# A change to a kernel

A Trainium2 kernel in raw Bass. Each change is traced through the code before it is run; then its result is given, and at the end why.

## The inputs

From the reference program:

~~~python
kernel_name = 'mk_dlrm_tower_d1_rec_r8_184d38'
~~~

The reference program's inputs, by name, type and shape:

~~~text
dense_ctx: float32 [1024, 16]
ids: int32 [1024, 39]
tbl_0: float32 [1000, 16]
tbl_1: float32 [1000, 16]
tbl_2: float32 [1250, 16]
tbl_3: float32 [125000, 16]
tbl_4: float32 [1000, 16]
tbl_5: float32 [125000, 16]
tbl_6: float32 [12500, 16]
tbl_7: float32 [1250, 16]
tbl_8: float32 [125000, 16]
tbl_9: float32 [1000, 16]
tbl_10: float32 [1250, 16]
tbl_11: float32 [12500, 16]
tbl_12: float32 [12500, 16]
tbl_13: float32 [125000, 16]
tbl_14: float32 [12500, 16]
tbl_15: float32 [12500, 16]
tbl_16: float32 [1250, 16]
tbl_17: float32 [1250, 16]
tbl_18: float32 [1000, 16]
tbl_19: float32 [1250, 16]
tbl_20: float32 [12500, 16]
tbl_21: float32 [12500, 16]
tbl_22: float32 [1250, 16]
tbl_23: float32 [12500, 16]
tbl_24: float32 [1250, 16]
tbl_25: float32 [1000, 16]
tbl_26: float32 [1000, 16]
tbl_27: float32 [125000, 16]
tbl_28: float32 [125000, 16]
tbl_29: float32 [125000, 16]
tbl_30: float32 [1000, 16]
tbl_31: float32 [12500, 16]
tbl_32: float32 [125000, 16]
tbl_33: float32 [12500, 16]
tbl_34: float32 [1250, 16]
tbl_35: float32 [125000, 16]
tbl_36: float32 [12500, 16]
tbl_37: float32 [125000, 16]
tbl_38: float32 [1250, 16]
W_top1: float32 [272, 512]
b_top1: float32 [512]
W_top2: float32 [512, 256]
b_top2: float32 [256]
W_top3: float32 [256, 1]
L0_rec_W0: float32 [1521, 128]
L0_rec_W1: float32 [2496, 128]
L0_rec_W2: float32 [2496, 128]
L0_rec_b0: float32 [128]
L0_rec_b1: float32 [128]
L0_rec_b2: float32 [128]
~~~

## The kernel

This version passes the check below. Lines that stand in the diff are not repeated here, as marked.

~~~python
from contextlib import ExitStack
import numpy as np
# ... lines 3 to 8 stand in the diff
ACT = mybir.ActivationFunctionType
AX = mybir.AxisListType
P = 128
FIELDS = 39
FP = 40
D = 16
XGF = 72
# ... lines 16 to 21 stand in the diff
H = 64
QI, QN = 5, 8
RJ, RN = 4, 16
PAIR_TILES = QI * RJ
ROT, ROWS0 = 3, 3 * FP
# ... lines 27 to 40 stand in the diff
        def sb(name, shape, dt=F32):
            return ctx.enter_context(nc.sbuf_tensor(name, shape, dt))
        def ps(name, shape):
            return ctx.enter_context(nc.psum_tensor(name, shape, F32))
        def sem(name):
# ... lines 46 to 53 stand in the diff
        wt3 = sb("wt3", [P, T2])
        bias = sb("bias", [P, 3])
        bt1 = sb("bt1", [P, T1])
# ... lines 57 to 87 stand in the diff
        ids_loaded = sem("ids_loaded")
# ... lines 89 to 103 stand in the diff
        h1_ready = sem("h1_ready")
        mlp2_done = sem("mlp2_done")
        h2_ready = sem("h2_ready")
        mlp3_done = sem("mlp3_done")
# ... lines 108 to 177 stand in the diff
                pool.dma_start(ids[:], io["ids"][g]).then_inc(ids_loaded, 16)
            def gather():
                for f in range(FIELDS):
                    nc.gpsimd.indirect_dma_start(
                        xg[:, f, :], None, tables[f],
                        bass.IndirectOffsetOnAxis(ids[:, f:f + 1].bitcast(U32), 0)).then_inc(gathered, 16)
            load_ids(0)
            nc.gpsimd.memset(ident[:], 0.0).then_inc(ident_zeroed, 1)
            nc.gpsimd.memset(xg[:, FIELDS:, :], 0.0).then_inc(pad_zeroed, 1)
            pool.wait_ge(ident_zeroed, 1)
            nc.gpsimd.affine_select(out=ident[:], in_=ident[:], compare_op=ALU.not_equal, fill=1.0, base=0,
                                    pattern=[[-1, P]], channel_multiplier=1).then_inc(ident_made, 1)
            pool.wait_ge(ids_loaded, 16)
            with pool.Fori(0, GROUPS - 1) as g:
                gather()
                pool.wait_ge(gathered, 16 * FIELDS * (g + 1))
                load_ids(g + 1)
                pool.wait_ge(x_transposed, K * (g + 1))
                pool.wait_ge(ids_loaded, 16 * (g + 2))
# ... lines 197 to 294 stand in the diff
            def mlp2(g):
                pe.wait_ge(h1_ready, g + 1)
                for t in range(T2):
                    for s in range(T1):
                        last = nc.tensor.matmul(h2_ps[:, t, :], wt2[:, s, t * P:(t + 1) * P], h1[:, s, :],
                                                start=(s == 0), stop=(s == T1 - 1))
                last.then_inc(mlp2_done, 1)
            def mlp3(g):
                pe.wait_ge(h2_ready, g + 1)
                for s in range(T2):
# ... lines 305 to 373 stand in the diff
                    last = nc.scalar.activation(h1[:, t, :], h1_ps[:, t, :], ACT.Relu, bias=bt1[:, t:t + 1])
                last.then_inc(h1_ready, 1)
            def mlp2(g):
                act.wait_ge(mlp2_done, g + 1)
                for t in range(T2):
                    last = nc.scalar.activation(h2[:, t, :], h2_ps[:, t, :], ACT.Relu, bias=bt2[:, t:t + 1])
                last.then_inc(h2_ready, 1)
# ... lines 381 to 411 stand in the diff
    Wp[:FIELDS, :FIELDS] = W.reshape(FIELDS, FIELDS, S)
    ab, ba = np.zeros((2, ROWS0, sum(TILES0), S), W.dtype)
    t = 0
    for u, tiles in enumerate(TILES0):
        for v in range(4 - tiles, 4):
            for c in range(ROT):
                for f in range(FP):
                    a, b = (f + FAR * u) % FP, (f + ROT * v + c) % FP
                    ab[FP * c + f, t] = Wp[a, b]
                    if (a - b) % FP not in (0, FP // 2):
                        ba[FP * c + f, t] = Wp[b, a]
            t += 1
    return ab, ba
def tile_rows12(W, maps):
    Wp = np.zeros((QN * QI, H, S), W.dtype)
    Wp[:FIELDS] = W.reshape(FIELDS, H, S)[:, :, maps]
    return Wp.reshape(QN, QI, RN, RJ, S).transpose(2, 0, 1, 3, 4).reshape(P, PAIR_TILES, S)
def kernel(**inputs):
    import concourse.bacc as bacc
    from concourse.bass_utils import run_bass_kernel_spmd
    a = {name: np.asarray(v) for name, v in inputs.items()}
    direct_first = np.r_[H:S, 0:H]
    w0a, w0b = tile_rows0(a["L0_rec_W0"])
    top1 = a["W_top1"]
    arrays = {
        "ids": a["ids"].reshape(GROUPS, P, FIELDS),
        "w0a": w0a, "w0b": w0b,
        "w1": tile_rows12(a["L0_rec_W1"], direct_first),
        "w2": tile_rows12(a["L0_rec_W2"], np.arange(S)),
        "wt1": np.stack([np.concatenate([top1[H:S], top1[0:H]]), top1[S:2 * S]], axis=1),
        "wt1d": top1[2 * S:],
        "wt2": a["W_top2"].reshape(T1, P, M2).transpose(1, 0, 2),
        "wt3": a["W_top3"].reshape(T2, P).T,
        "bias": np.stack([a["L0_rec_b0"], a["L0_rec_b1"][direct_first], a["L0_rec_b2"]], axis=1),
        "bt1": a["b_top1"].reshape(T1, P).T,
        "bt2": a["b_top2"].reshape(T2, P).T,
        "dense": a["dense_ctx"].T,
    }
    arrays |= {f"tbl_{f}": a[f"tbl_{f}"] for f in range(FIELDS)}
    arrays = {name: np.ascontiguousarray(v) for name, v in arrays.items()}
    nc = bacc.Bacc("TRN2", target_bir_lowering=False, num_devices=1)
    io = {name: nc.dram_tensor("in_" + name, v.shape, mybir.dt.from_np(v.dtype), kind="ExternalInput").ap()
          for name, v in arrays.items()}
    io["out"] = nc.dram_tensor("out_y", (1, BATCH), F32, kind="ExternalOutput").ap()
    build(nc, io, [io[f"tbl_{f}"] for f in range(FIELDS)])
    r = run_bass_kernel_spmd(nc, [{"in_" + name: v for name, v in arrays.items()}], core_ids=[0])
    return r.results[0]["out_y"].reshape(BATCH, 1)
~~~

## The check

Each version is built for the chip and then run in the instruction-level simulator with its race detector on. The run must end, and the outputs must be finite and agree with the reference within bounds. A version can fail by a data race, a semaphore race, a deadlock, NaN or inf, wrong values, a read of memory that it has not written, or a refusal by the build. The simulator fills memory that was never written with NaN and refuses most reads of bytes that still belong to an earlier tile. The race detector takes semaphore waits and drains, with what follows from them, as order. Queue order serves between TensorE's matmuls and transposes, except in the row-tile case below; on another engine it does not order a compute instruction's write after an earlier compute instruction's read, whatever the distance. It also counts as data races, when nothing orders them, two engines on one PSUM bank and 32-partition quadrant, reads included; two matmuls from different row tiles of one tiling mode into one bank and quadrant; and two Pool instructions in which different Q7 cores both read or both write the same 16 partitions, the cores being counted from each operand's start partition. A wait on an engine's compute instruction covers its earlier compute instructions. Most reads of SBUF or PSUM bytes last written under another tensor's name are refused, padding included.

## Change 1, to the kernel above

~~~diff
--- before.py
+++ after.py
@@ -3,6 +3,7 @@
 import concourse.bass as bass
 from concourse import mybir
 F32 = mybir.dt.float32
+F32R = mybir.dt.float32r
 I32 = mybir.dt.int32
 U32 = mybir.dt.uint32
 ALU = mybir.AluOpType
@@ -16,6 +17,7 @@
 BATCH = 1024
 GROUPS = BATCH // P
 K = 4
+CHUNKS = GROUPS * K
 DK = D // K
 N = DK * P
 S = 128
@@ -27,14 +29,36 @@
 FAR = 23
 TILES0 = (4, 3)
 DOUBLE = 2 * FP
-RING = 4
-SLOTS0 = 2 * K
-SLOTS12 = QI * K
-SLOTS = SLOTS0 + 2 * SLOTS12
-ACCS = 3 * K
 M1, M2 = 512, 256
 T1, T2 = M1 // P, M2 // P
 DENSE = 16
+SPLIT_OPS = ((0,), (0, 1), (0, 1))
+PLAIN_OPS = ((1,), (2, 3, 4), (2, 3, 4))
+ORDER = ((1, 0), (2, 0, 3, 1, 4), (2, 0, 3, 1, 4))
+PLAIN_RING, SPLIT_RING, ACC_RING = 4, 2, 4
+SPLIT_TILE = (0, 4, 12)
+SPLIT_TILES = 20
+class Chunk:
+    def __init__(self, g, k, first=None):
+        self.g, self.k = g, k
+        self.c = K * g + k
+        self.edge = self.c if isinstance(self.c, int) else None
+        self.like = Chunk(first, k) if first is not None else self
+def count_before(sizes, layer, chunk):
+    a, b, c = sizes
+    step = chunk.c + layer - 2
+    if chunk.edge is None or 0 <= chunk.edge + layer - 2 <= CHUNKS - 3:
+        return 2 * a + b + (a + b + c) * step + (0, a, a + b)[layer]
+    if step < 0:
+        return (step + 2) * a + (0, a, 0)[layer]
+    full = 2 * a + b + (a + b + c) * (CHUNKS - 2)
+    return full + (step - (CHUNKS - 2)) * (b + c) + (0, 0, b if step == CHUNKS - 2 else 0)[layer]
+def plain_no(layer, chunk, op):
+    return count_before([len(x) for x in PLAIN_OPS], layer, chunk) + PLAIN_OPS[layer].index(op)
+def split_no(layer, chunk, op):
+    return count_before([len(x) for x in SPLIT_OPS], layer, chunk) + SPLIT_OPS[layer].index(op)
+def acc_no(layer, chunk):
+    return count_before([1, 1, 1], layer, chunk)
 def build(nc, io, tables):
     ctx = ExitStack()
     with ctx:
@@ -46,8 +70,9 @@
             return ctx.enter_context(nc.semaphore(name))
         x_rows = nc.dram_tensor("x_rows", (GROUPS, K, DOUBLE, N), F32).ap()
         h_rows = [nc.dram_tensor(f"h{n}_rows", (GROUPS, K, H, N), F32).ap() for n in (1, 2)]
-        w0 = sb("w0", [ROWS0, sum(TILES0), S])
-        w12 = [sb(f"w{n}", [P, PAIR_TILES, S]) for n in (1, 2)]
+        wp0 = sb("wp0", [ROWS0, TILES0[1], S])
+        wp12 = [sb(f"wp{n}", [P, RJ * len(PLAIN_OPS[n]), S]) for n in (1, 2)]
+        ws = sb("ws", [P, 2, SPLIT_TILES, S], F32R)
         wt1 = sb("wt1", [P, 2, M1])
         wt1d = sb("wt1d", [DENSE, M1])
         wt2 = sb("wt2", [P, T1, M2])
@@ -57,31 +82,36 @@
         bt2 = sb("bt2", [P, T2])
         dense_y = sb("dense_y", [33, BATCH])
         dense = dense_y[0:DENSE, :]
+        y = dense_y[32:33, :]
         ident = sb("ident", [P, P])
         ids = sb("ids", [P, FIELDS], I32)
         xg = sb("xg", [P, XGF, D])
-        xt = sb("xt", [FP, K, N])
-        lx = sb("lx", [ROWS0, 2, 2, N])
-        ly = sb("ly", [ROWS0, 2, 4, N])
-        xa = sb("xa", [P, K, QI, N])
-        hb = sb("hb", [P, K, RJ, N])
-        z = sb("z", [P, RING, 4, N])
-        hst = sb("hst", [P, K, N])
+        xt = sb("xt", [FP, 2, N])
+        lx = sb("lx", [ROWS0, 2, N])
+        ly = sb("ly", [ROWS0, 4, N])
+        xa = sb("xa", [P, 2, QI, N])
+        hb = [sb(f"hb{n}", [P, RJ, N]) for n in (1, 2)]
+        zp = sb("zp", [P, PLAIN_RING, 4, N])
+        zs = sb("zs", [P, SPLIT_RING, 4, N])
+        zh = sb("zh", [P, SPLIT_RING, 4, N], F32R)
+        zl = sb("zl", [P, SPLIT_RING, 4, N], F32R)
+        hst = sb("hst", [P, N])
         r01 = sb("r01", [P, K, N])
         r2 = sb("r2", [P, K, N])
-        zs01 = sb("zs01", [P, P])
-        zs2 = sb("zs2", [P, P])
+        sum01 = sb("sum01", [P, 2, P])
+        sum2 = sb("sum2", [P, P])
         h1 = sb("h1", [P, T1, P])
         h2 = sb("h2", [P, T2, P])
-        y = dense_y[32:33, :]
-        acc = [ps(f"acc{k}", [P, N]) for k in range(K)]
+        acc = [ps(f"acc{k}", [P, N]) for k in range(ACC_RING)]
         xt_ps = [ps(f"xt_ps{i}", [P, N]) for i in range(2)]
         h1_ps = ps("h1_ps", [P, T1, P])
         h2_ps = ps("h2_ps", [P, 4, P])
-        w0_loaded = sem("w0_loaded")
-        w_loaded = [sem(f"w{n}_loaded") for n in (1, 2)]
+        w_loaded = sem("w_loaded")
+        wp_loaded = sem("wp_loaded")
         small_loaded = sem("small_loaded")
         w0_folded = sem("w0_folded")
+        w_high = sem("w_high")
+        w_low = sem("w_low")
         ident_zeroed = sem("ident_zeroed")
         pad_zeroed = sem("pad_zeroed")
         ident_made = sem("ident_made")
@@ -89,15 +119,20 @@
         gathered = sem("gathered")
         x_transposed = sem("x_transposed")
         xt_copied = sem("xt_copied")
-        x_stored = sem("x_stored")
-        l0_loaded = [sem(f"l0_loaded{i}") for i in range(2)]
-        xa_loaded = [sem(f"xa_loaded{k}") for k in range(K)]
-        hb_loaded = [sem(f"hb_loaded{k}") for k in range(K)]
-        z_ready = sem("z_ready")
-        z_used = sem("z_used")
+        x_stored = [sem(f"x_stored{i}") for i in range(2)]
+        l0_loaded = sem("l0_loaded")
+        xa_loaded = [sem(f"xa_loaded{i}") for i in range(2)]
+        hb_loaded = [sem(f"hb{n}_loaded") for n in (1, 2)]
+        plain_ready = sem("plain_ready")
+        plain_used = sem("plain_used")
+        split_product = sem("split_product")
+        high_ready = sem("high_ready")
+        split_ready = sem("split_ready")
+        split_used = sem("split_used")
         acc_copied = sem("acc_copied")
         h_copied = sem("h_copied")
-        h_stored = [[sem(f"h{n}_stored{k}") for k in range(K)] for n in (1, 2)]
+        h_stored = [sem(f"h{n}_stored") for n in (1, 2)]
+        r01_halved = sem("r01_halved")
         r01_summed = sem("r01_summed")
         r2_summed = sem("r2_summed")
         mlp1_done = sem("mlp1_done")
@@ -108,70 +143,82 @@
         y_ready = sem("y_ready")
         y_stored = sem("y_stored")
         block = ctx.enter_context(nc.Block())
-        def slot0(g, k, u):
-            return SLOTS * g + 2 * k + u
-        def slot12(g, layer, k, i):
-            return SLOTS * g + SLOTS0 + SLOTS12 * (layer - 1) + QI * k + i
-        def acc_no(g, layer, k):
-            return ACCS * g + K * layer + k
+        def steps_of(g, j, first=None):
+            f = 0 if first is None else first
+            return [Chunk(g + (j + ahead) // K, (j + ahead) % K, None if first is None else f + (j + ahead) // K)
+                    for ahead in (2, 1, 0)]
+        def edge_step(c):
+            return [Chunk(x // K, x % K) if 0 <= x < CHUNKS else None for x in (c + 2, c + 1, c)]
+        LAST = CHUNKS - 1
+        AFTER_LOOP = range(K * (GROUPS - 1) + 1, CHUNKS)
         def window(view, steps):
             return bass.AP(view.tensor, view.offset, steps)
         SMALL = [(wt1, "wt1"), (wt1d, "wt1d"), (wt2, "wt2"), (wt3, "wt3"), (bias, "bias"), (bt1, "bt1"),
                  (bt2, "bt2"), (dense, "dense")]
+        def flat(ap):
+            return ap.rearrange("p a s -> p (a s)")
+        raw = [zp[0:ROWS0, 2, 0, 0:4 * S], flat(zp[:, 0])[:, 0:8 * S], flat(zp[:, 1])[:, 0:8 * S]]
+        w0b = flat(zp[0:ROWS0, 3])[:, 0:7 * S]
         @block.sync
         def _(sp):
-            sp.dma_start(w0[:], io["w0a"]).then_inc(w0_loaded, 16)
-            sp.dma_start(z[0:ROWS0, 0, 0:2, :].rearrange("p a n -> p (a n)")[:, 0:7 * S],
-                         io["w0b"].rearrange("p t s -> p (t s)")).then_inc(w0_loaded, 16)
+            sp.dma_start(raw[0], flat(io["w0a"][:, 0:4])).then_inc(w_loaded, 16)
+            sp.dma_start(flat(wp0[:]), flat(io["w0a"][:, 4:7])).then_inc(w_loaded, 16)
+            sp.dma_start(w0b, flat(io["w0b"])).then_inc(w_loaded, 16)
+            for n in (1, 2):
+                sp.dma_start(raw[n], flat(io[f"w{n}"][:, 0:8])).then_inc(w_loaded, 16)
+                sp.dma_start(wp12[n - 1][:], io[f"w{n}"][:, 8:]).then_inc(wp_loaded, 16)
             for dst, name in SMALL:
-                sp.dma_start(dst[:], io[name]).then_inc(small_loaded, 16)
-            for n in range(2):
-                sp.dma_start(w12[n][:], io[f"w{n + 1}"]).then_inc(w_loaded[n], 16)
-            def load_l0(g, k):
-                rows = x_rows[g, k]
+                sp.dma_start(dst[:] if dst is not dense else dst, io[name]).then_inc(small_loaded, 16)
+            def load_l0(x):
+                sp.wait_ge(x_stored[x.k % 2], 32 * (2 * x.g + x.k // 2 + 1))
                 for c in range(ROT):
-                    sp.dma_start(lx[FP * c:FP * (c + 1), k % 2],
-                                 window(rows, [[N, FP], [FAR * N, 2], [1, N]])).then_inc(l0_loaded[k % 2], 16)
-                    sp.dma_start(ly[FP * c:FP * (c + 1), k % 2],
-                                 window(x_rows[g, k, c:c + 1], [[N, FP], [ROT * N, 4], [1, N]])
-                                 ).then_inc(l0_loaded[k % 2], 16)
-            def load_xa(g, k):
-                sp.dma_start(xa[:, k], window(x_rows[g, k], [[0, RN], [QI * N, QN], [1, QI * N]])
-                             ).then_inc(xa_loaded[k], 16)
-            def load_hb(g, layer, k):
-                sp.wait_ge(h_stored[layer - 1][k], 16 * (g + 1))
-                sp.dma_start(hb[:, k], window(h_rows[layer - 1][g, k], [[RJ * N, RN], [0, QN], [1, RJ * N]])
-                             ).then_inc(hb_loaded[k], 16)
-            sp.wait_ge(x_stored, 32)
-            load_l0(0, 0)
-            load_l0(0, 1)
-            load_xa(0, 0)
-            sp.wait_ge(z_ready, slot0(0, 0, 1) + 1)
-            load_l0(0, 2)
-            load_hb(0, 1, 0)
-            sp.wait_ge(z_ready, slot0(0, 1, 1) + 1)
-            load_l0(0, 3)
-            for k in range(1, K):
-                load_xa(0, k)
-                load_hb(0, 1, k)
+                    sp.dma_start(lx[FP * c:FP * (c + 1)],
+                                 window(x_rows[x.g, x.k], [[N, FP], [FAR * N, 2], [1, N]])).then_inc(l0_loaded, 16)
+                    sp.dma_start(ly[FP * c:FP * (c + 1)],
+                                 window(x_rows[x.g, x.k, c:c + 1], [[N, FP], [ROT * N, 4], [1, N]])
+                                 ).then_inc(l0_loaded, 16)
+            def load_xa(x, i):
+                sp.dma_start(xa[:, x.k % 2, i], window(x_rows[x.g, x.k, i:i + 1], [[0, RN], [QI * N, QN], [1, N]])
+                             ).then_inc(xa_loaded[x.k % 2], 16)
+            def load_hb(layer, x):
+                sp.wait_ge(h_stored[layer - 1], 16 * (x.c + 1))
+                sp.dma_start(hb[layer - 1][:], window(h_rows[layer - 1][x.g, x.k],
+                                                      [[RJ * N, RN], [0, QN], [1, RJ * N]])
+                             ).then_inc(hb_loaded[layer - 1], 16)
+            def used(layer, x, op):
+                sp.wait_ge(plain_ready, plain_no(layer, x, op) + 1)
+            def step(now, after):
+                x0, x1, x2 = now
+                n0, n1, n2 = after
+                if n0:
+                    used(0, x0, 1)
+                    load_l0(n0)
+                if n1:
+                    used(1, x1, QI - 1)
+                    load_hb(1, n1)
+                    for op, free in ((2, (0, 2)), (3, (1, 3)), (4, (4,))):
+                        if x2:
+                            used(2, x2, op)
+                        for i in free:
+                            load_xa(n1, i)
+                if n2:
+                    if x2:
+                        used(2, x2, QI - 1)
+                    load_hb(2, n2)
+            c0, c1 = Chunk(0, 0), Chunk(0, 1)
+            load_l0(c0)
+            for i in range(QI):
+                load_xa(c0, i)
+            used(0, c0, 1)
+            load_l0(c1)
+            load_hb(1, c0)
+            step(edge_step(-1), edge_step(0))
+            step(edge_step(0), edge_step(1))
             with sp.Fori(0, GROUPS - 1) as g:
-                for k in range(K):
-                    sp.wait_ge(z_ready, slot12(g, 1, k, QI - 1) + 1)
-                    load_hb(g, 2, k)
-                sp.wait_ge(x_stored, 32 * (g + 2))
-                load_l0(g + 1, 0)
-                load_l0(g + 1, 1)
-                for k in range(K):
-                    sp.wait_ge(z_ready, slot12(g, 2, k, QI - 1) + 1)
-                    load_xa(g + 1, k)
-                for k in range(K):
-                    if k < 2:
-                        sp.wait_ge(z_ready, slot0(g + 1, k, 1) + 1)
-                        load_l0(g + 1, k + 2)
-                    load_hb(g + 1, 1, k)
-            for k in range(K):
-                sp.wait_ge(z_ready, slot12(GROUPS - 1, 1, k, QI - 1) + 1)
-                load_hb(GROUPS - 1, 2, k)
+                for j in range(1, K + 1):
+                    step(steps_of(g, j, 0), steps_of(g, j + 1, 0))
+            for c in AFTER_LOOP:
+                step(edge_step(c), edge_step(c + 1))
         @block.gpsimd
         def _(pool):
             def load_ids(g):
@@ -197,98 +244,139 @@
             gather()
         @block.vector
         def _(dve):
-            dve.wait_ge(w0_loaded, 32)
-            nc.vector.tensor_tensor(w0[:].rearrange("p t s -> p (t s)"), w0[:].rearrange("p t s -> p (t s)"),
-                                    z[0:ROWS0, 0, 0:2, :].rearrange("p a n -> p (a n)")[:, 0:7 * S],
-                                    ALU.add).then_inc(w0_folded, 1)
-            dve.wait_ge(w0_folded, 1)
-            def free_slot(n, static=None):
-                if static is None or static >= RING:
-                    dve.wait_ge(z_used, n - RING + 1)
-            def products0(g, k, first=False):
-                dve.wait_ge(l0_loaded[k % 2], 16 * 2 * ROT * (2 * g + k // 2 + 1))
-                for u, tiles in enumerate(TILES0):
-                    n = slot0(g, k, u)
-                    free_slot(n, slot0(0, k, u) if first else None)
-                    nc.vector.tensor_tensor(
-                        z[0:ROWS0, (2 * k + u) % RING, 0:tiles, :],
-                        lx[:, k % 2, u:u + 1, :].to_broadcast([ROWS0, tiles, N]),
-                        ly[:, k % 2, 4 - tiles:4, :], ALU.mult).then_inc(z_ready, 1)
-            def products12(g, layer, k):
-                dve.wait_ge(xa_loaded[k], 16 * (g + 1))
-                dve.wait_ge(hb_loaded[k], 16 * (2 * g + layer))
-                for i in range(QI):
-                    free_slot(slot12(g, layer, k, i))
-                    nc.vector.tensor_tensor(
-                        z[:, slot12(0, layer, k, i) % RING],
-                        xa[:, k, i:i + 1, :].to_broadcast([P, RJ, N]), hb[:, k], ALU.mult).then_inc(z_ready, 1)
+            dve.wait_ge(w_loaded, 16 * 5)
+            nc.vector.tensor_tensor(raw[0], raw[0], w0b[:, 0:4 * S], ALU.add).then_inc(w0_folded, 1)
+            nc.vector.tensor_tensor(flat(wp0[:]), flat(wp0[:]), w0b[:, 4 * S:], ALU.add).then_inc(w0_folded, 1)
+            for layer in range(3):
+                rows = ROWS0 if layer == 0 else P
+                tiles = slice(SPLIT_TILE[layer], SPLIT_TILE[layer] + (4 if layer == 0 else 8))
+                dve.wait_ge(w_high, layer + 1)
+                nc.vector.tensor_tensor(flat(ws[0:rows, 1, tiles]), raw[layer],
+                                        flat(ws[0:rows, 0, tiles]).bitcast(F32), ALU.subtract).then_inc(w_low, 1)
+            def operands(layer, x, op):
+                if layer == 0:
+                    tiles = TILES0[op]
+                    return (lx[:, op:op + 1, :].to_broadcast([ROWS0, tiles, N]), ly[:, 4 - tiles:4, :])
+                return xa[:, x.k % 2, op:op + 1, :].to_broadcast([P, RJ, N]), hb[layer - 1][:]
+            def z_slot(ring, n, layer, tiles=4):
+                return ring[0:ROWS0 if layer == 0 else P, n, 0:tiles, :]
+            def plain(layer, x, op):
+                n = plain_no(layer, x, op)
+                if x.edge is None or n >= PLAIN_RING:
+                    dve.wait_ge(plain_used, n - PLAIN_RING + 1)
+                a, b = operands(layer, x, op)
+                out = z_slot(zp, plain_no(layer, x.like, op) % PLAIN_RING, layer, TILES0[1] if layer == 0 else 4)
+                nc.vector.tensor_tensor(out, a, b, ALU.mult).then_inc(plain_ready, 1)
+            def split(layer, x, op):
+                a, b = operands(layer, x, op)
+                out = z_slot(zs, split_no(layer, x.like, op) % SPLIT_RING, layer)
+                nc.vector.tensor_tensor(out, a, b, ALU.mult).then_inc(split_product, 1)
+            def low(layer, x, op):
+                n = split_no(layer, x.like, op) % SPLIT_RING
+                dve.wait_ge(high_ready, split_no(layer, x, op) + 1)
+                nc.vector.tensor_tensor(z_slot(zl, n, layer), z_slot(zs, n, layer),
+                                        z_slot(zh, n, layer).bitcast(F32), ALU.subtract).then_inc(split_ready, 1)
             def sum_positions(out, r, done):
-                nc.vector.tensor_reduce(out[:], r[:].rearrange("p k (d b) -> p b (k d)", b=P), AX.X,
+                nc.vector.tensor_reduce(out, r.rearrange("p k (d b) -> p b (k d)", b=P), AX.X,
                                         ALU.add).then_inc(done, 1)
-            def sum01(g):
-                dve.wait_ge(acc_copied, acc_no(g, 1, K - 1) + 1)
-                sum_positions(zs01, r01, r01_summed)
-            def sum2(g):
-                dve.wait_ge(acc_copied, acc_no(g, 2, K - 1) + 1)
-                sum_positions(zs2, r2, r2_summed)
-            def group(g):
-                for k in range(K):
-                    products12(g, 1, k)
-                for k in range(K):
-                    products12(g, 2, k)
-                    if k == 1:
-                        sum01(g)
-            for k in range(K):
-                products0(0, k, first=True)
+            def half01(x):
+                half = x.k // 2
+                dve.wait_ge(acc_copied, acc_no(1, x) + 1)
+                sum_positions(sum01[:, half, :], r01[:, x.k - 1:x.k + 1], r01_halved)
+                if half:
+                    dve.wait_ge(r01_halved, 2 * (x.g + 1))
+                    nc.vector.tensor_tensor(sum01[:, 1, :], sum01[:, 0, :], sum01[:, 1, :],
+                                            ALU.add).then_inc(r01_summed, 1)
+            def all2(x):
+                dve.wait_ge(acc_copied, acc_no(2, x) + 1)
+                sum_positions(sum2[:], r2[:], r2_summed)
+            def step(now, odd=False, group_done=None):
+                x0, x1, x2 = now
+                if x0:
+                    dve.wait_ge(l0_loaded, 16 * 2 * ROT * (x0.c + 1))
+                    split(0, x0, 0)
+                    plain(0, x0, 1)
+                if x1:
+                    dve.wait_ge(xa_loaded[x1.k % 2], 16 * QI * (2 * x1.g + x1.k // 2 + 1))
+                    dve.wait_ge(hb_loaded[0], 16 * (x1.c + 1))
+                    split(1, x1, 0)
+                if x0:
+                    low(0, x0, 0)
+                if odd:
+                    half01(x2)
+                if x1:
+                    plain(1, x1, 2)
+                    split(1, x1, 1)
+                    low(1, x1, 0)
+                    plain(1, x1, 3)
+                    low(1, x1, 1)
+                    if group_done:
+                        all2(group_done)
+                    plain(1, x1, 4)
+                if x2:
+                    dve.wait_ge(hb_loaded[1], 16 * (x2.c + 1))
+                    split(2, x2, 0)
+                    plain(2, x2, 2)
+                    split(2, x2, 1)
+                    low(2, x2, 0)
+                    plain(2, x2, 3)
+                    low(2, x2, 1)
+                    plain(2, x2, 4)
+            for c in (-2, -1, 0):
+                step(edge_step(c))
             with dve.Fori(0, GROUPS - 1) as g:
-                group(g)
-                for k in range(K):
-                    products0(g + 1, k)
-                    if k == 1:
-                        sum2(g)
-            group(GROUPS - 1)
-            sum2(GROUPS - 1)
+                for j in range(1, K + 1):
+                    step(steps_of(g, j, 0), odd=j % 2 == 1, group_done=Chunk(g, K - 1, 0) if j == K else None)
+            for c in AFTER_LOOP:
+                step(edge_step(c), odd=c % 2 == 1)
+            all2(Chunk(GROUPS - 1, K - 1))
         @block.tensor
         def _(pe):
-            def transposes(g, first=False):
+            def transpose(g, k):
                 pe.wait_ge(gathered, 16 * FIELDS * (g + 1))
-                for k in range(K):
-                    if not (first and k < 2):
-                        pe.wait_ge(xt_copied, K * g + k - 1)
-                    for d in range(DK):
-                        last = nc.tensor.transpose(xt_ps[k % 2][0:XGF, d * P:(d + 1) * P],
-                                                   xg[:, :, k * DK + d], ident[:])
-                    last.then_inc(x_transposed, 1)
-            def open_acc(g, layer, k, first=False):
-                if not first:
-                    pe.wait_ge(acc_copied, acc_no(g, layer, k) - K + 1)
-            def layer0(g, k, first=False):
-                open_acc(g, 0, k, first)
-                t = 0
-                for u, tiles in enumerate(TILES0):
-                    pe.wait_ge(z_ready, slot0(g, k, u) + 1)
-                    for v in range(tiles):
-                        last = nc.tensor.matmul(acc[k][:], w0[:, t, :], z[0:ROWS0, (2 * k + u) % RING, v, :],
-                                                start=(t == 0), stop=(t == sum(TILES0) - 1))
-                        t += 1
-                    last.then_inc(z_used, 1)
-            def layer12(g, layer, k):
-                open_acc(g, layer, k)
-                for i in range(QI):
-                    pe.wait_ge(z_ready, slot12(g, layer, k, i) + 1)
-                    for j in range(RJ):
-                        t = RJ * i + j
-                        last = nc.tensor.matmul(acc[k][:], w12[layer - 1][:, t, :],
-                                                z[:, slot12(0, layer, k, i) % RING, j, :],
-                                                start=(t == 0), stop=(t == PAIR_TILES - 1))
-                    last.then_inc(z_used, 1)
+                if k >= 2 or not isinstance(g, int):
+                    pe.wait_ge(xt_copied, K * g + k - 1)
+                for d in range(DK):
+                    last = nc.tensor.transpose(xt_ps[k % 2][0:XGF, d * P:(d + 1) * P], xg[:, :, k * DK + d],
+                                               ident[:])
+                last.then_inc(x_transposed, 1)
+            def layer_ops(layer, x, ops):
+                rows = ROWS0 if layer == 0 else P
+                a = acc_no(layer, x)
+                out = acc[acc_no(layer, x.like) % ACC_RING][:]
+                for op in ops:
+                    first, final = op == ORDER[layer][0], op == ORDER[layer][-1]
+                    if first and (x.edge is None or a >= ACC_RING):
+                        pe.wait_ge(acc_copied, a - ACC_RING + 1)
+                    tiles = TILES0[op] if layer == 0 else RJ
+                    if op in PLAIN_OPS[layer]:
+                        pe.wait_ge(plain_ready, plain_no(layer, x, op) + 1)
+                        slot = plain_no(layer, x.like, op) % PLAIN_RING
+                        w = wp0 if layer == 0 else wp12[layer - 1]
+                        t0 = 0 if layer == 0 else RJ * (op - 2)
+                        passes = [(w[:, t0 + j, :], zp[0:rows, slot, j, :]) for j in range(tiles)]
+                        used = plain_used
+                    else:
+                        pe.wait_ge(split_ready, split_no(layer, x, op) + 1)
+                        slot = split_no(layer, x.like, op) % SPLIT_RING
+                        t0 = SPLIT_TILE[layer] + RJ * op
+                        passes = []
+                        for j in range(tiles):
+                            high, low = ws[0:rows, 0, t0 + j, :], ws[0:rows, 1, t0 + j, :]
+                            zhj, zlj = zh[0:rows, slot, j, :], zl[0:rows, slot, j, :]
+                            passes += [(low, zhj), (high, zlj), (high, zhj)]
+                        used = split_used
+                    for n, (w, z) in enumerate(passes):
+                        last = nc.tensor.matmul(out, w, z, start=(first and n == 0),
+                                                stop=(final and n == len(passes) - 1))
+                    last.then_inc(used, 1)
             def mlp1(g):
                 pe.wait_ge(r01_summed, g + 1)
                 pe.wait_ge(r2_summed, g + 1)
                 for t in range(T1):
                     m = slice(t * P, (t + 1) * P)
-                    nc.tensor.matmul(h1_ps[:, t, :], wt1[:, 0, m], zs01[:], start=True, stop=False)
-                    nc.tensor.matmul(h1_ps[:, t, :], wt1[:, 1, m], zs2[:], start=False, stop=False)
+                    nc.tensor.matmul(h1_ps[:, t, :], wt1[:, 0, m], sum01[:, 1, :], start=True, stop=False)
+                    nc.tensor.matmul(h1_ps[:, t, :], wt1[:, 1, m], sum2[:], start=False, stop=False)
                     last = nc.tensor.matmul(h1_ps[:, t, :], wt1d[:, m], dense[:, bass.ds(g * P, P)],
                                             start=False, stop=True)
                 last.then_inc(mlp1_done, 1)
@@ -305,69 +393,92 @@
                     last = nc.tensor.matmul(h2_ps[0:1, 2, :], wt3[:, s:s + 1], h2[:, s, :],
                                             start=(s == 0), stop=(s == T2 - 1))
                 last.then_inc(mlp3_done, 1)
+            def step(now, j=0, next_group=None, group_done=None):
+                x0, x1, x2 = now
+                if next_group is not None and j <= 2:
+                    transpose(next_group, 0 if j == 1 else 3)
+                if x0:
+                    layer_ops(0, x0, ORDER[0])
+                if next_group is not None and j == 1:
+                    transpose(next_group, 1)
+                if x1:
+                    layer_ops(1, x1, ORDER[1])
+                if next_group is not None and j == 1:
+                    transpose(next_group, 2)
+                if group_done is not None:
+                    mlp1(group_done)
+                if x2:
+                    layer_ops(2, x2, ORDER[2][:2])
+                    if group_done is not None:
+                        mlp2(group_done)
+                    layer_ops(2, x2, ORDER[2][2:3])
+                    if group_done is not None:
+                        mlp3(group_done)
+                    layer_ops(2, x2, ORDER[2][3:])
             pe.wait_ge(pad_zeroed, 1)
             pe.wait_ge(ident_made, 1)
-            transposes(0, first=True)
-            pe.wait_ge(w0_folded, 1)
             for k in range(K):
-                layer0(0, k, first=True)
-            for n in range(2):
-                pe.wait_ge(w_loaded[n], 16)
+                transpose(0, k)
+            pe.wait_ge(w0_folded, 2)
+            pe.wait_ge(w_low, 3)
+            pe.wait_ge(wp_loaded, 32)
             pe.wait_ge(small_loaded, 16 * len(SMALL))
+            for c in (-2, -1, 0):
+                step(edge_step(c))
             with pe.Fori(0, GROUPS - 1) as g:
-                for k in range(K):
-                    layer12(g, 1, k)
-                transposes(g + 1)
-                for k in range(K):
-                    layer12(g, 2, k)
-                for k in range(K):
-                    layer0(g + 1, k)
-                    if k == 2:
-                        mlp1(g)
-                mlp2(g)
-                mlp3(g)
-            for layer in (1, 2):
-                for k in range(K):
-                    layer12(GROUPS - 1, layer, k)
+                for j in range(1, K + 1):
+                    step(steps_of(g, j, 0), j, next_group=g + 1 if j <= 2 else None,
+                         group_done=g if j == K else None)
+            for c in AFTER_LOOP:
+                step(edge_step(c))
             mlp1(GROUPS - 1)
             mlp2(GROUPS - 1)
             mlp3(GROUPS - 1)
         @block.scalar
         def _(act):
-            def copy_xt(g, first=False):
-                if not first:
-                    act.wait_ge(x_stored, 32 * g)
-                for k in range(K):
-                    act.wait_ge(x_transposed, K * g + k + 1)
-                    nc.scalar.copy(xt[:, k, :], xt_ps[k % 2][0:FP, :]).then_inc(xt_copied, 1)
-                act.wait_ge(xt_copied, K * (g + 1))
+            def high(layer, x, op):
+                n = split_no(layer, x, op)
+                slot = split_no(layer, x.like, op) % SPLIT_RING
+                rows = ROWS0 if layer == 0 else P
+                if x.edge is None or n >= SPLIT_RING:
+                    act.wait_ge(split_used, n - SPLIT_RING + 1)
+                act.wait_ge(split_product, n + 1)
+                nc.scalar.copy(zh[0:rows, slot], zs[0:rows, slot]).then_inc(high_ready, 1)
+            def copy_xt(g, k):
+                if k >= 2 or not isinstance(g, int):
+                    act.wait_ge(x_stored[k % 2], 32 * (2 * g + k // 2))
+                act.wait_ge(x_transposed, K * g + k + 1)
+                nc.scalar.copy(xt[:, k % 2, :], xt_ps[k % 2][0:FP, :]).then_inc(xt_copied, 1)
+                act.wait_ge(xt_copied, K * g + k + 1)
                 for copy in range(2):
-                    act.dma_start(x_rows[g, :, FP * copy:FP * (copy + 1)].rearrange("k f n -> f k n"),
-                                  xt[:]).then_inc(x_stored, 16)
+                    act.dma_start(x_rows[g, k, FP * copy:FP * (copy + 1)], xt[:, k % 2, :]
+                                  ).then_inc(x_stored[k % 2], 16)
             def relu(out, in_, col):
                 rows = slice(out.start_partition(), out.start_partition() + out.shape[0])
                 return nc.scalar.activation(out, in_, ACT.Relu, bias=bias[rows, col:col + 1])
-            def hidden(g, layer, k, rows):
-                relu(hst[rows, k, :], acc[k][rows, :], layer).then_inc(h_copied, 1)
-            def store_hidden(g, layer, k, rows):
-                act.wait_ge(h_copied, 2 * K * g + K * layer + k + 1)
-                act.dma_start(h_rows[layer][g, k], hst[rows, k, :]).then_inc(h_stored[layer][k], 16)
-            low, high = slice(0, H), slice(H, S)
-            def layer0(g, k, first=False):
-                act.wait_ge(z_used, slot0(g, k, 1) + 1)
-                hidden(g, 0, k, low)
-                store_hidden(g, 0, k, low)
-                if not first:
-                    act.wait_ge(r01_summed, g)
-                relu(r01[high, k, :], acc[k][high, :], 0).then_inc(acc_copied, 1)
-            def layer1(g, k):
-                act.wait_ge(z_used, slot12(g, 1, k, QI - 1) + 1)
-                hidden(g, 1, k, high)
-                store_hidden(g, 1, k, high)
-                relu(r01[low, k, :], acc[k][low, :], 1).then_inc(acc_copied, 1)
-            def layer2(g, k):
-                act.wait_ge(z_used, slot12(g, 2, k, QI - 1) + 1)
-                relu(r2[:, k, :], acc[k][:], 2).then_inc(acc_copied, 1)
+            def hidden(layer, x, src, rows):
+                n = count_before([1, 1, 0], layer, x)
+                relu(hst[rows, :], src[rows, :], layer).then_inc(h_copied, 1)
+                act.wait_ge(h_copied, n + 1)
+                act.dma_start(h_rows[layer][x.g, x.k], hst[rows, :]).then_inc(h_stored[layer], 16)
+            low_rows, high_rows = slice(0, H), slice(H, S)
+            def out0(x):
+                act.wait_ge(split_used, split_no(0, x, 0) + 1)
+                src = acc[acc_no(0, x.like) % ACC_RING]
+                if x.edge == 1:
+                    act.wait_ge(h_stored[0], 16)
+                hidden(0, x, src, low_rows)
+                if x.k % 2 == 0 and (x.edge is None or x.edge >= K):
+                    act.wait_ge(r01_halved, 2 * x.g + x.k // 2 - 1)
+                relu(r01[high_rows, x.k, :], src[high_rows, :], 0).then_inc(acc_copied, 1)
+            def out1(x):
+                act.wait_ge(plain_used, plain_no(1, x, QI - 1) + 1)
+                src = acc[acc_no(1, x.like) % ACC_RING]
+                hidden(1, x, src, high_rows)
+                relu(r01[low_rows, x.k, :], src[low_rows, :], 1).then_inc(acc_copied, 1)
+            def out2(x):
+                act.wait_ge(plain_used, plain_no(2, x, QI - 1) + 1)
+                relu(r2[:, x.k, :], acc[acc_no(2, x.like) % ACC_RING][:], 2).then_inc(acc_copied, 1)
             def mlp1(g):
                 act.wait_ge(mlp1_done, g + 1)
                 for t in range(T1):
@@ -381,31 +492,56 @@
             def mlp3(g):
                 act.wait_ge(mlp3_done, g + 1)
                 nc.scalar.copy(y[:, bass.ds(g * P, P)], h2_ps[0:1, 2, :]).then_inc(y_ready, 1)
+            def step(now, before2=None, j=0, next_group=None, group_done=None):
+                x0, x1, x2 = now
+                if x0:
+                    high(0, x0, 0)
+                if next_group is not None and j <= 2:
+                    copy_xt(next_group, 0 if j == 1 else 3)
+                if x1:
+                    high(1, x1, 0)
+                if before2:
+                    out2(before2)
+                if x1:
+                    high(1, x1, 1)
+                if x0:
+                    out0(x0)
+                if next_group is not None and j == 1:
+                    copy_xt(next_group, 1)
+                if x2:
+                    high(2, x2, 0)
+                    high(2, x2, 1)
+                if x1:
+                    out1(x1)
+                if next_group is not None and j == 1:
+                    copy_xt(next_group, 2)
+                if group_done is not None:
+                    mlp1(group_done)
+                    mlp2(group_done)
+                    mlp3(group_done)
+            act.wait_ge(w_loaded, 16 * 5)
+            act.wait_ge(w0_folded, 1)
+            for layer in range(3):
+                rows = ROWS0 if layer == 0 else P
+                tiles = slice(SPLIT_TILE[layer], SPLIT_TILE[layer] + (4 if layer == 0 else 8))
+                nc.scalar.copy(flat(ws[0:rows, 0, tiles]), raw[layer]).then_inc(w_high, 1)
             act.wait_ge(small_loaded, 16 * len(SMALL))
-            copy_xt(0, first=True)
             for k in range(K):
-                layer0(0, k, first=True)
+                copy_xt(0, k)
+            for c in (-2, -1, 0):
+                step(edge_step(c))
             with act.Fori(0, GROUPS - 1) as g:
-                for k in range(K):
-                    layer1(g, k)
-                copy_xt(g + 1)
-                for k in range(K):
-                    layer2(g, k)
-                for k in range(K):
-                    layer0(g + 1, k)
-                    if k == 2:
-                        mlp1(g)
-                mlp2(g)
-                mlp3(g)
-            for k in range(K):
-                layer1(GROUPS - 1, k)
-            for k in range(K):
-                layer2(GROUPS - 1, k)
+                for j in range(1, K + 1):
+                    step(steps_of(g, j, 0), Chunk(g, j - 1, 0), j, next_group=g + 1 if j <= 2 else None,
+                         group_done=g if j == K else None)
+            for c in AFTER_LOOP:
+                step(edge_step(c), edge_step(c - 1)[2])
+            out2(Chunk(GROUPS - 1, K - 1))
             mlp1(GROUPS - 1)
             mlp2(GROUPS - 1)
             mlp3(GROUPS - 1)
             act.wait_ge(y_ready, GROUPS)
-            act.dma_start(io["out"], y[:]).then_inc(y_stored, 16)
+            act.dma_start(io["out"], y).then_inc(y_stored, 16)
             act.wait_ge(y_stored, 16)
 def tile_rows0(W):
     Wp = np.zeros((FP, FP, S), W.dtype)
~~~

### Trace

1. Hunks in order.
- `F32R`, `CHUNKS` = 32.
- Ring constants replaced by `PLAIN_RING` 4, `SPLIT_RING` 2, `ACC_RING` 4; `count_before` numbers the operations.
- `w0`/`w12` become `wp0`, `wp12`, `ws` (F32R).
- `xt`, `lx`, `ly`, `xa`, `hb`, `hst` shrink; `z` becomes `zp`, `zs`, `zh`, `zl`; `sum01`, `sum2`.
- New semaphores for the weight split and the plain and split rings; `h_stored` per layer, one `l0_loaded`.
- `raw` and `w0b` are staged inside `zp`; sync loads pipelined by step.
- Vector: fold, weight low parts, `plain`, `split`, `low`, `half01`, `all2`.
- Tensor: three-pass split matmuls, single `transpose`.
- Scalar: `high`, `copy_xt`, `out0..2`, weight high parts.

2. Shapes. `N` = 4·128 = 512, `S` = 128. `raw[0]` is `zp[0:120, 2, 0, 0:512]`, `raw[1]` and `raw[2]` are the first 1024 columns of slots 0 and 1, `w0b` the first 896 columns of slot 3. The four regions are disjoint. `ws` tiles 0:4, 4:12, 12:20 fill `SPLIT_TILES` = 20. Layer 0 writes and reads rows 0:120 only, so no unwritten row is read.

3. SBUF per partition, in KiB: wp0 1.5, wp12 12, ws 20, wt1 4, wt1d 2, wt2 4, dense_y 4, ident 0.5, xg 4.5, xt 4, lx 4, ly 8, xa 20, hb 16, zp 32, zs 16, zh 16, zl 16, hst 2, r01 8, r2 8, sum01 1, sum2 0.5, h1 2, h2 1. That is 207. In bytes: 211968, plus wt3 8, bias 12, bt1 16, bt2 8, ids 156, giving 212168. The Trainium skill, "SBUF — State Buffer", gives about 208 KiB usable; about 650 bytes remain, enough for small alignment padding. PSUM: 4 + 2 + 1 + 1 = 8 banks, as before.

4. Numbering. Plain sizes are (1,3,3). Step −2: layer 0 chunk 0 is 0. Step −1: layer 0 chunk 1 is 1, layer 1 chunk 0 is 1+1 = 2, then 3, 4. Step 0 starts at 2+3 = 5. A full step has 7 plain operations, a group 28, a multiple of 4; split 5·4 = 20, even; acc 12, a multiple of 4. So `x.like` gives the right slot on every trip. Tail: steps 30 and 31 drop layer 0, then layer 1; `full + (b+c)` at step 31 is right for layer 2. `AFTER_LOOP` is 29..31.

5. Staging in `zp`: is each first overwrite ordered after the set-up reads? The set-up reads are these:
- fold 1 reads slot 2 and slot 3 columns 0:512, `then_inc(w0_folded, 1)`;
- fold 2 reads `w0b[:, 4 * S:]`, slot 3 columns 512:896;
- ScalarE copies read `raw[layer]`, counted on `w_high`;
- three VectorE subtracts read `raw[0]`, `raw[1]`, `raw[2]`, each `then_inc(w_low, 1)`.
The old code had `dve.wait_ge(w0_folded, 1)` after its fold read `z`. That wait is removed, and the vector block contains no wait on `w_low` or `w0_folded`.

6. First overwrite. Step −2 on VectorE: `dve.wait_ge(l0_loaded, 96)`, `split(0, x0, 0)` into `zs`, then `plain(0, x0, 1)` with n = 0. `x.edge` is 0 and `n >= PLAIN_RING` is false, so `plain_used` is not waited on. The write goes to `zp[0:120, 0, 0:3, :]`, flat columns 0:1536, which covers `raw[1]`. ScalarE's read of `raw[1]` is ordered by `dve.wait_ge(w_high, layer + 1)`. VectorE's own read is the layer 1 subtract.

7. Is there an indirect order from that subtract to the write? The chain of `l0_loaded` runs back through `sp.wait_ge(x_stored[0], 32)`, ScalarE's `copy_xt(0, 0)`, and `x_transposed` to the transposes of group 0.
- ScalarE before `copy_xt` waits on `w_loaded`, `w0_folded` ≥ 1, `small_loaded`, `x_transposed`. `w0_folded` ≥ 1 covers fold 1 only, which precedes the subtracts.
- TensorE runs `transpose(0, k)` for all k before `pe.wait_ge(w_low, 3)`, so `x_transposed` carries nothing of `w_low`.
- `w_high` ≥ 3 carries again fold 1 only.
No wait that VectorE passes before this write depends on `w_low` ≥ 2. Queue order on VectorE does not order a write after an earlier read, at any distance. The read of `raw[1]` and the write by `plain(0, x0, 1)` are unordered: a data race on `zp` slot 0, on every schedule.

8. Is anything met earlier? Fold 1 writes `raw[0]`; the subtract reads it after `w_high` ≥ 1, which follows `act.wait_ge(w0_folded, 1)`: ordered. `w_loaded` ≥ 80 is the total of five DMAs; `wp_loaded` ≥ 32 of two. `xt` slot reuse at k = 2 waits `x_stored[0]` ≥ 32·(0+1), both stores. The store for k = 2 is issued after that wait, and the sync engine's wait at 32 falls on a point ScalarE itself waited for. `l0_loaded` ≥ 96 is the six loads of chunk 0; chunk 1's loads follow `used(0, c0, 1)`.

9. Remaining staging overwrites. `plain` n = 1 writes slot 1 (`raw[2]`). By then `low(0, x0, 0)` has waited `high_ready` ≥ 1, which follows `split_product` ≥ 1, a VectorE instruction later than all subtracts; a wait on it covers the earlier ones. Slots 1, 2, 3 are therefore ordered. Only n = 0 comes before the first `low`.

10. `zs` ring. `split` has no wait of its own. Split n+2 overwrites the slot read by `high` n and `low` n. Step −1: split 1 writes slot 1, fresh. Split 2 writes slot 0, read by `low` 0; before it `hb_loaded[0]` ≥ 16 traces back through `h_stored[0]`, `out0`, `split_used` ≥ 1, `split_ready` ≥ 1, which is `low` 0: closed. Split 3 writes slot 1, read by `low` 1; between them `plain(1, x1, 2)` has n = 2 and no wait, and `hb_loaded[0]` covers only `low` 0. Unless a later line orders it, and none is printed, this is a second unordered write after a read, met after the one in step 7.

11. Operands. `ws`, `zh`, `zl` are written as F32R by ScalarE and VectorE in SBUF and read by matmul with both operands F32R; each is read under its own name. No DMA has an F32R destination, so the cast rule of the Trainium skill, "DMA: Bandwidth & Descriptors", is not touched. Whether the build accepts plain and float32r matmuls in one accumulation group, the Trainium skill does not say. Two-input VectorE operands all start at partition 0.

12. Accumulators. `start` is set on the first pass of `ORDER[layer][0]`, each `acc` has its own bank, and reuse waits `acc_copied` ≥ a − 3. ScalarE's `acc_copied` order per step is `out2`, `out0`, `out1`, matching the numbering; `out0` waits for the last op of `ORDER[0]`, the split.

13. Weighing. Space fits by about 650 bytes and no printed operand breaks a stated rule, so the build is expected to go through, with some doubt over float32r. The unordered overwrite of `raw[1]` by the first `plain` is certain on every schedule and comes in step −2; the `zs` overwrite follows in step −1. The forecast is a data race on `zp`.

Verdict before the run: it fails with a data race (chance of passing: 5 in 100).

### Result

The version failed with a data race.

~~~text
RaceCondition: Single-core race (core 0)
WRITE(zp) without proper synchronization with prior op READ(zp) which is DVE instruction #4, but this WRITE is only synchronized with DVE instructions through #1.
Prior Instruction I-730 : DVE TensorTensor wait:S[w_high]>=2 out=[dt.float32r@ws_set+3072:[[5120, 128], [1, 1024]]] in=[dt.float32@zp_set:[[8192, 128], [1, 1024]], dt.float32@ws_set+512:[[5120, 128], [1, 1024]]] op=AluOpType.subtract  update:S[w_low]++1
Current Instruction I-735 : DVE TensorTensor out=[dt.float32@zp_set:[[8192, 120], [1, 1536]]] in=[dt.float32@lx_set+512:[[1024, 120], [0, 3], [1, 512]], dt.float32@ly_set+512:[[2048, 120], [1, 1536]]] op=AluOpType.mult  update:S[plain_ready]++1
~~~

## Trying a fix

Steps 6 and 7 found it: I-735, `plain` n = 0, overwrites `raw[1]` while I-730, VectorE instruction #4, has no counted completion; VectorE is synchronized only through #1. A `w_low` wait is needed. Step 10's `zs` reuse is the same slip: `split` needs `split_ready`.

~~~diff
--- before.py
+++ after.py
@@ -254,4 +254,5 @@
                 nc.vector.tensor_tensor(flat(ws[0:rows, 1, tiles]), raw[layer],
                                         flat(ws[0:rows, 0, tiles]).bitcast(F32), ALU.subtract).then_inc(w_low, 1)
+            dve.wait_ge(w_low, 3)
             def operands(layer, x, op):
                 if layer == 0:
@@ -269,4 +270,7 @@
                 nc.vector.tensor_tensor(out, a, b, ALU.mult).then_inc(plain_ready, 1)
             def split(layer, x, op):
+                n = split_no(layer, x, op)
+                if x.edge is None or n >= SPLIT_RING:
+                    dve.wait_ge(split_ready, n - SPLIT_RING + 1)
                 a, b = operands(layer, x, op)
                 out = z_slot(zs, split_no(layer, x.like, op) % SPLIT_RING, layer)
~~~

`w_low` at 3 completes both folds and all three subtracts before any product. `split` n then waits for `low` n − 2, which itself waited for `high` n − 2, so both readers of the `zs` slot are finished. Each awaited `low` stands earlier in VectorE's order, so no deadlock follows. Remaining doubt: float32r accuracy and a hidden race in the long pipeline; passing is likelier. Chance of passing: 83 in 100.

The patched version passed the check.

The patched version passed the simulator's check; it was not run on a chip. I-730 does count its completion, on `w_low`; what was missing is a VectorE wait on that count. Both waits supply missing order, so the patch cures the fault. `w_low` at 3 also holds the first product for the layer 2 subtract, which reads `raw[2]` in slot 1 and nothing in slot 0. The change's split passes and rings stay whole. The `split_ready` wait was tested only together with the other, so its need is not proven by a run.

## Why change 1 failed

The rule is the check's: off TensorE, queue order does not order a compute instruction's write after an earlier compute instruction's read. The earlier kernel closed its staging in `z` with `dve.wait_ge(w0_folded, 1)`, which the change dropped.

On a chip this first race is likely harmless (not run): two VectorE instructions lie between the pair, and the Trainium skill, "VectorE: DVE Perf Modes", measured that one intervening op clears a same-engine read-after-write. It does not measure write-after-read.

The trace in hindsight. Step 7 decided it: it followed the waits before the first `plain` and found only fold 1 covered; step 6 named the pair. The 212168 bytes of step 3 recount, though its limit rested on the approximate 208 KiB. The run got past the build, which bears out the fit judged in step 3 and settles the builder's acceptance of the float32r groups left open in step 11. The `zs` race of step 10 appears in no run, but the patched version adds the wait that closes it.

To carry over. When set-up data is staged inside a ring buffer whose first trips skip the ring's wait, list every reader of the staged bytes, those on the writing engine included, and find, for each of them, a semaphore wait or a drain that covers it before the first ring write to those bytes. Do the same for a new ring whose producer has no wait of its own.
